# A change to a kernel

A Trainium2 kernel in raw Bass. Each change is traced through the code before it is run; then its result is given, and at the end why.

## The inputs

From the reference program:

~~~python
kernel_name = 'mk_adj_ffn_d1_adj_r2_a80c9a'
~~~

The reference program's inputs, by name, type and shape:

~~~text
x: float32 [128, 128, 128]
adj: int32 [128, 128, 128]
L0_gnn_a0: float32 [128, 1]
L0_gnn_a1: float32 [128, 1]
L0_gnn_a2: float32 [128, 1]
L0_gnn_a3: float32 [128, 1]
L0_gnn_bias: float32 [128]
L0_ffn_gate_w: float32 [128, 16]
L0_ffn_gate_b: float32 [16]
L0_ffn_w1: float32 [16, 128, 256]
L0_ffn_w2: float32 [16, 128, 256]
L0_ffn_w3: float32 [16, 256, 128]
~~~

## The kernel

This version passes the check below. Parts that the changes do not touch are left out, as marked.

~~~python
from contextlib import ExitStack
import concourse.bass as bass
from concourse import mybir
G, P, D = 128, 128, 128
E, HID = 16, 256
KINDS = 4
GB = 4
GROUPS = G // GB
EPS = 1e-5
NEG = -1.0e30
TOKENS = G * P
CAP = TOKENS + P
FULL_TILES = 2 * TOKENS // P
TILES = FULL_TILES + E - 1
DUMMY = E * CAP
XS_ROWS = DUMMY + E * P
Y_ROWS = 2 * TOKENS + 2 * E * P
ROW = D + 2
TPG = FULL_TILES // GROUPS
LAG = 5
RING = 16
YRING = 8
NEW = TPG + E - 1
LAST = TILES - (TPG * (GROUPS - 1) - (E - 1))
LIST = TILES + LAST
DEPTH = 4
ALU = mybir.AluOpType
ACT = mybir.ActivationFunctionType
# ... lines 29 to 31 left out
U32 = mybir.dt.uint32
I32 = mybir.dt.int32
X = mybir.AxisListType.X
def build(nc, x, adj, a0, a1, a2, a3, bias, gate_w, gate_b, w1, w2, w3, out):
    xs = nc.dram_tensor("dispatched", [XS_ROWS, ROW], F32, kind="Internal").ap()
    y = nc.dram_tensor("expert_rows", [Y_ROWS, D], F32, kind="Internal").ap()
    with ExitStack() as ctx:
        def sb(name, shape, dt=F32):
            return ctx.enter_context(nc.sbuf_tensor(name, shape, dt))
        def ps(name):
            return ctx.enter_context(nc.psum_tensor(name, [P, 512], F32))
        def sem(name):
            return ctx.enter_context(nc.semaphore(name))
# ... lines 45 to 49 left out
        st = sb("st", [P, 2 * GB, 6])
        mv = sb("mv", [P, 2 * GB, 2])
        ve = sb("ve", [P, 2 * GB])
# ... lines 53 to 65 left out
        lg = sb("lg", [P, GB, E])
# ... lines 67 to 81 left out
        run = sb("run", [P, E])
# ... lines 83 to 88 left out
        padx = sb("padx", [P, E, ROW])
        padi = sb("padi", [P, E], I32)
        padi2 = sb("padi2", [P, E], I32)
        pslot = sb("pslot", [P, E], U32)
# ... lines 93 to 122 left out
        gbr = sb("gbr", [P, E])
        wt = sb("wt", [P, E])
        iop = sb("iop", [P, 1])
        bE = ctx.enter_context(nc.psum_tensor("bE", [P, 2, 512], F32))
        bT, bR, bH0, bH1, bXH, bO = [ps(n) for n in ("bT", "bR", "bH0", "bH1", "bXH", "bO")]
        bH = [bH0, bH1]
        adjTp = bR[:, 0:GB * P // 2].bitcast(BF16)
        s_x = [sem(f"x_landed{b}") for b in range(2)]
        s_adj = [sem(f"adj_landed{b}") for b in range(2)]
        s_w = sem("weights_landed")
# ... lines 133 to 136 left out
        s_dummy = sem("dummy_tiles_stored")
        s_ln = sem("norm_steps")
        s_h = sem("h_written")
        s_adjb = sem("adj_cast")
        s_th = sem("h_transposed")
        s_sc = sem("h_scaled")
        s_adjT = sem("adjT_copied")
# ... lines 144 to 153 left out
        s_x1 = sem("x1_written")
        s_h2 = sem("h2_written")
        s_t2 = sem("h2_transposed")
        s_h2T = sem("h2T_copied")
        s_lg = sem("logits")
        s_rt = sem("route_steps")
# ... lines 160 to 162 left out
        s_so = sem("slot_steps")
        s_li = sem("list_steps")
        s_list = sem("list_appended")
        s_disp = [sem(f"dispatched{b}") for b in range(2)]
        s_padi = sem("pad_slots")
# ... lines 168 to 183 left out
        def wait(eng, s, count):
            if not isinstance(count, int) or count > 0:
                eng.wait_ge(s, count)
        def apart(eng):
            eng.sem_inc(s_apart, 1)
        def bc(ap, shape):
            return ap.to_broadcast(shape)
        ORDER = [("OUT", 1), ("F", 0), ("X1", 0), ("T1", 0), ("EVA", 0), ("F", 1), ("D0", 2), ("NA", 0), ("EVB", 0), ("F", 2),
                 ("D1", 2), ("NB", 0), ("EVC", 0), ("F", 3), ("D2", 2), ("MASK", 0), ("E01", 0), ("H2", 1), ("T2", 1), ("F", 4),
                 ("D3", 2), ("CP01", 0), ("H2T", 1), ("LOG", 1), ("HX", 1), ("H1", -1), ("E23", 0), ("F", 5), ("RA", 1),
                 ("F", 6), ("RB", 1), ("TANH", 0), ("PREF", 1), ("F", 7), ("ADJ", -1), ("SLOT", 1)]
        NORMS = ("X1", "NA", "NB")
        LAST_S = (TILES - 1 + DEPTH + TPG * LAG) // (2 * TPG)
        def walk(fn, s, first, last):
            for b in range(2):
                for step, back in ORDER:
                    if step == "F":
                        c = TPG * (b - LAG) + back
                        if 2 * TPG * last + c >= 0 and 2 * TPG * first + c < TILES + DEPTH:
                            fn("F", s, b, c)
                        continue
                    at = b - back
                    lo, hi = 2 * first + at, 2 * last + at
                    if hi >= 0 and lo < (GROUPS + 2 if step in NORMS else GROUPS):
                        fn(step, s + at // 2 if at // 2 else s, at % 2, None)
        LOOP = (4, GROUPS // 2 - 1)
        def program(eng, fn):
            for s in range(LOOP[0]):
                walk(fn, s, s, s)
            with eng.Fori(LOOP[0], LOOP[1]) as s:
                walk(fn, s, LOOP[0], LOOP[1] - 1)
            for s in range(LOOP[1], LAST_S + 1):
                walk(fn, s, s, s)
        def has(s, c):
            return not isinstance(s, int) or 0 <= 2 * TPG * s + c < TILES
        def tile(s, c):
            return s * (2 * TPG) + c
        def lap(s, c, ring):
            per = 2 * TPG // ring
            return s * per + (c // ring) + 1
        NORM = 14
        LI = 17
        hxv = [h[:, :].rearrange("p (c g r) -> p c g r", c=2, r=ROW) for h in hx]
        @block.sync
        def _(sp):
            x_g = x.rearrange("g p d -> p g d")
            adj_g = adj.rearrange("g i j -> i g j")
            def load_group(u, s, b):
                if isinstance(u, int) and u >= GROUPS:
                    return
                sp.dma_start(xall[:, bass.ds(u * (GB * D), GB * D)].rearrange("p (g d) -> p g d", g=GB),
                             x_g[:, bass.ds(u * GB, GB), :]).then_inc(s_x[b], 16)
                sp.dma_start(adji[b][:, :].rearrange("p (g d) -> p g d", g=GB),
                             adj_g[:, bass.ds(u * GB, GB), :]).then_inc(s_adj[b], 16)
            load_group(0, 0, 0)
            sp.dma_start(acol[:, 0:1], a0).then_inc(s_small, 16)
            sp.dma_start(acol[:, 1:2], a1).then_inc(s_small, 16)
            sp.dma_start(acol[:, 2:3], a2).then_inc(s_small, 16)
            sp.dma_start(acol[:, 3:4], a3).then_inc(s_small, 16)
            sp.dma_start(biasr[:, :], bias.rearrange("(a d) -> a d", a=1).to_broadcast([P, D])).then_inc(s_small, 16)
            sp.dma_start(gbr[:, :], gate_b.rearrange("(a d) -> a d", a=1).to_broadcast([P, E])).then_inc(s_small, 16)
            sp.dma_start(gw[:, :], gate_w).then_inc(s_small, 16)
            load_group(1, 0, 1)
            w12v = w12[:, :].rearrange("p (e w h) -> p e w h", e=E, w=2)
            sp.dma_start(w12v[:, :, 0, :], w1.rearrange("e d h -> d e h")).then_inc(s_w, 16)
            sp.dma_start(w12v[:, :, 1, :], w2.rearrange("e d h -> d e h")).then_inc(s_w, 16)
            sp.dma_start(w3s[:, :].rearrange("p (e c o) -> p e c o", e=E, c=2),
                         w3.rearrange("e (c p) o -> p e c o", c=2)).then_inc(s_w, 16)
            sp.wait_ge(s_pad0, 1)
            sp.dma_start(xs[DUMMY:DUMMY + E * P, :].rearrange("(e p) r -> p e r", p=P), padx[:, :, :]).then_inc(s_dummy, 16)
            sp.wait_ge(s_dummy, 16)
            def body(step, s, b, c):
                u = s * 2 + b
                if step == "T1" and not (isinstance(s, int) and u + 2 >= GROUPS):
                    wait(sp, s_adjb, u + 1)
                    apart(sp)
                    load_group(u + 2, s + 1, b)
                if step == "F" and has(s, c):
                    if (c + TPG * LAG) % TPG == 0:
                        if not (isinstance(s, int) and u - 2 > GROUPS):
                            wait(sp, s_list, u - 2)
                            apart(sp)
                            wait(sp, s_disp[1 - b], (s - 1 + b) * (2 * GB * 16))
                        if isinstance(s, int) and u == GROUPS + 2:
                            sp.wait_ge(s_pads, 16 * E)
                    row = sp.value_load(listR[0:1, bass.ds(tile(s, c), 1)], min_val=0, max_val=XS_ROWS - P)
                    wait(sp, s_y[c % YRING], 16 * lap(s, c - RING, YRING))
                    sp.dma_start(xg[c % RING][:, :], xs[bass.ds(row, P), :]).then_inc(s_xg[c % RING], 16)
# ... lines 272 to 286 left out
        def _(pool):
# ... lines 288 to 316 left out
            def body(step, s, b, c):
                u = s * 2 + b
                if step == "T1":
                    wait(pool, s_lk, u)
                    apart(pool)
                    nc.gpsimd.memset(sel[:, :], NEG).then_inc(s_clr, 1)
                if step in ("D0", "D1", "D2", "D3"):
                    if step == "D0":
                        pool.wait_ge(s_hx, u + 1)
                        pool.wait_ge(s_gate, u + 1)
                        apart(pool)
                    for n in range(2 * int(step[1]), 2 * int(step[1]) + 2):
                        nc.gpsimd.indirect_dma_start(
                            out=xs[:, :], out_offset=bass.IndirectOffsetOnAxis(ap=slot[b][:, n:n + 1], axis=0),
                            in_=hx[b][:, n * ROW:(n + 1) * ROW], in_offset=None).then_inc(s_disp[b], 16)
                if step == "NB" and isinstance(s, int) and u == GROUPS + 1:
                    pool.wait_ge(s_padi, 2)
                    for e in range(E):
                        nc.gpsimd.indirect_dma_start(
                            out=xs[:, :], out_offset=bass.IndirectOffsetOnAxis(ap=pslot[:, e:e + 1], axis=0),
                            in_=padx[:, e, :], in_offset=None).then_inc(s_pads, 16)
                if step == "F" and has(s, c - DEPTH):
                    o = c - DEPTH
                    wait(pool, s_yo, tile(s, o) + 1)
                    apart(pool)
                    nc.gpsimd.indirect_dma_start(
                        out=y[:, :],
                        out_offset=bass.IndirectOffsetOnAxis(ap=xg[o % RING][:, D:D + 1].bitcast(U32), axis=0),
                        in_=yo[o % YRING][:, :], in_offset=None).then_inc(s_y[o % YRING], 16)
            program(pool, body)
        @block.tensor
        def _(pe):
            pe.wait_ge(s_c, 18)
            pe.wait_ge(s_small, 16 * 7)
            def body(step, s, b, c):
                u = s * 2 + b
                if step == "T1":
                    wait(pe, s_h, u + 1)
                    wait(pe, s_x1, u)
                    for g in range(GB):
                        last = nc.tensor.transpose(bT[:, g * P:(g + 1) * P], hN[b][:, g * D:(g + 1) * D], ident[:, :])
                    last.then_inc(s_th, 1)
                    wait(pe, s_adjb, u + 1)
                    wait(pe, s_so, u * 6 - 6)
                    for g in range(GB):
                        last = nc.tensor.transpose(adjTp[:, g * P:(g + 1) * P], adjb[:, g * P:(g + 1) * P], identb[:, :])
                    last.then_inc(s_th, 1)
                if step in ("E01", "E23"):
                    wait(pe, s_sc, u + 1)
                    pair = 0 if step == "E01" else 1
                    wait(pe, s_sel, (u * 2 + pair) * KINDS)
                    for g in (2 * pair, 2 * pair + 1):
                        nc.tensor.matmul(bE[:, g % 2, :], hT[:, g * P:(g + 1) * P], sc[:, g, :, :].rearrange("p k i -> p (k i)"),
                                         start=True, stop=True).then_inc(s_e, 1)
                if step == "OUT":
                    if isinstance(s, int) and u == 0:
                        pe.wait_ge(s_bias, 8)
                    wait(pe, s_h2T, u)
                    nc.tensor.matmul(bT[:, :], ones[:, :], bias3[:, :], start=True, stop=False, skip_group_check=True)
                    wait(pe, s_al, u + 1)
                    for g in range(GB):
                        last = nc.tensor.matmul(bT[:, g * D:(g + 1) * D], al[:, g * P:(g + 1) * P], hN[b][:, g * D:(g + 1) * D],
                                                start=False, stop=True, skip_group_check=True)
                    last.then_inc(s_go, 1)
                if step == "T2":
                    wait(pe, s_h2, u + 1)
                    wait(pe, s_sc, (u + 2) if not (isinstance(s, int) and u + 1 >= GROUPS) else GROUPS)
                    for g in range(GB):
                        last = nc.tensor.transpose(bT[:, g * P:(g + 1) * P], hxv[b][:, 0, g, 0:D], ident[:, :])
                    last.then_inc(s_t2, 1)
                if step == "LOG":
                    wait(pe, s_h2T, u + 1)
                    wait(pe, s_adjT, (u + 2) if not (isinstance(s, int) and u + 1 >= GROUPS) else GROUPS)
                    for g in range(GB):
                        last = nc.tensor.matmul(bR[:, g * E:(g + 1) * E], h2T[:, g * P:(g + 1) * P], gw[:, :], start=True, stop=True)
                    last.then_inc(s_lg, 1)
                if step == "PREF":
                    wait(pe, s_rt, u * 14 + 13)
                    n = GB * E
                    nc.tensor.matmul(bR[:, n:2 * n], tri[:, :], dsp[:, :], start=True, stop=False, skip_group_check=True)
                    for g in range(1, GB):
                        nc.tensor.matmul(bR[:, n + g * E:2 * n], ones[:, :], dsp[:, 0:n - g * E], start=False, stop=(g == GB - 1),
                                         skip_group_check=True)
                    for g in range(GB):
                        last = nc.tensor.matmul(bR[:, 2 * n:2 * n + E], ones[:, :], dsp[:, g * E:(g + 1) * E],
                                                start=False, stop=(g == GB - 1), skip_group_check=True)
                    last.then_inc(s_pf, 1)
                if step == "F":
                    slot_f(s, b, c)
            def slot_f(s, b, c):
                u = s * 2 + b
                x_, h_, t_, o_ = c, c - 1, c - 3, c - DEPTH
                if isinstance(s, int) and tile(s, c) == 0:
                    pe.wait_ge(s_w, 48)
                if has(s, x_) or has(s, t_):
                    if (c + TPG * LAG) % TPG == 0 and not (isinstance(s, int) and u - 2 > GROUPS):
                        wait(pe, s_list, u - 2)
                    wait(pe, s_xh, tile(s, c))
                    last = None
                    if has(s, x_):
                        wait(pe, s_xg[x_ % RING], 16 * lap(s, x_, RING))
                        last = nc.tensor.transpose(bXH[:, 0:P], xg[x_ % RING][:, 0:D], ident[:, :])
                    if has(s, t_):
                        wait(pe, s_hid, tile(s, t_) + 1)
                        for h in range(2):
                            last = nc.tensor.transpose(bXH[:, (1 + h) * P:(2 + h) * P], hid[t_ % 2][:, h * P:(h + 1) * P], ident[:, :])
                    last.then_inc(s_tp, 1)
                if has(s, h_):
                    e = pe.value_load(listE[0:1, bass.ds(tile(s, h_), 1)], min_val=0, max_val=E - 1)
                    wait(pe, s_xh, tile(s, h_) + 1)
                    wait(pe, s_hid, tile(s, h_) - 1)
                    nc.tensor.matmul(bH[h_ % 2][:, :], xh[h_ % 2][:, 0:P], w12[:, bass.ds(e * (2 * HID), 2 * HID)],
                                     start=True, stop=True).then_inc(s_hp, 1)
                if has(s, o_):
                    e = pe.value_load(listE[0:1, bass.ds(tile(s, o_), 1)], min_val=0, max_val=E - 1)
                    wait(pe, s_xh, tile(s, c))
                    wait(pe, s_yo, tile(s, o_))
                    for h in range(2):
                        last = nc.tensor.matmul(bO[:, 0:D], xh[(c - 1) % 2][:, (1 + h) * P:(2 + h) * P],
# ... lines 436 to 439 left out
        def _(act):
            act.wait_ge(s_small, 16 * 7)
            def apply(into, u, g, n):
                return nc.scalar.activation(into, xall[:, bass.ds(u * (GB * D) + g * D, D)], ACT.Identity,
                                            bias=nmr[:, n:n + 1], scale=rs[:, n:n + 1])
            def body(step, s, b, c):
# ... lines 446 to 453 left out
                if step == "EVC":
                    nc.scalar.activation(hT[:, :], bT[:, :], ACT.Copy).then_inc(s_sc, 1)
                    wait(act, s_th, u * 2 + 2)
                    wait(act, s_mask, u)
                    nc.scalar.activation(adjT[:, :], adjTp[:, :], ACT.Copy).then_inc(s_adjT, 1)
                if step == "H2":
                    act.wait_ge(s_ln, (u + 2) * NORM + NORM)
                    wait(act, s_disp[b], s * (2 * GB * 16))
                    for g in range(GB):
                        last = apply(hxv[b][:, 0, g, 0:D], u, g, g)
                    last.then_inc(s_h2, 1)
                if step == "HX":
                    wait(act, s_h2, u + 1)
                    nc.scalar.activation(hxv[b][:, 1, :, 0:D], hxv[b][:, 0, :, 0:D], ACT.Copy).then_inc(s_hx, 1)
                if step == "H1":
                    wait(act, s_ln, u * NORM + NORM)
                    wait(act, s_go, u - 1)
                    for g in range(GB):
                        last = apply(hN[b][:, g * D:(g + 1) * D], u, g, GB + g)
                    last.then_inc(s_h, 1)
                if step == "RB":
                    wait(act, s_rt, u * 14 + 14)
                    wait(act, s_gate, u)
                    nc.scalar.activation(th[:, :], dlt[:, :], ACT.Tanh, scale=0.5).then_inc(s_gt, 1)
# ... lines 478 to 483 left out
                if step == "ADJ":
                    act.wait_ge(s_adj[b], s * 16 + 16)
                    wait(act, s_th, u * 2)
                    nc.scalar.activation(adjb[:, :], adji[b][:, :], ACT.Copy).then_inc(s_adjb, 1)
                if step == "H2T":
                    wait(act, s_t2, u + 1)
                    wait(act, s_lg, u)
                    nc.scalar.activation(h2T[:, :], bT[:, :], ACT.Copy).then_inc(s_h2T, 1)
                if step == "F":
# ... lines 493 to 522 left out
        def _(dve):
# ... lines 524 to 530 left out
            v.memset(taili[:, :], 0).then_inc(s_cv, 1)
            v.tensor_copy(padx[:, :, D:D + 1].bitcast(U32), padi[:, :]).then_inc(s_pad0, 1)
            dve.wait_ge(s_cv, 1)
            v.tensor_single_scalar(bres[:, :], biasr[:, :], 2.0, ALU.mult).then_inc(s_bias, 1)
            for i in range(3):
                dve.wait_ge(s_bias, 3 * i + 1 if i else 1)
                v.tensor_copy(bpart[:, :], bres[:, :]).then_inc(s_bias, 1)
                dve.wait_ge(s_bias, 3 * i + 2)
                v.tensor_copy(bias3[32 * i:32 * i + 1, :].rearrange("p (g d) -> p g d", g=GB),
                              bc(bpart[32 * i:32 * i + 1, None, :], [1, GB, D])).then_inc(s_bias, 1)
                if i < 2:
                    v.tensor_tensor(bres[:, :], bres[:, :], bpart[:, :], ALU.subtract).then_inc(s_bias, 1)
                dve.wait_ge(s_bias, 3 * i + (4 if i < 2 else 3))
            def norm(t, lo, hi):
                at = t * NORM
                apart(dve)
                for g in range(lo, hi):
                    last = v.bn_stats(st[:, g, :], rows(t - 2 if g < GB else t, g % GB))
                last.then_inc(s_ln, 1)
                yield
                dve.wait_ge(s_ln, at + 1)
                apart(dve)
                for g in range(lo, hi):
                    last = v.bn_aggr(mv[:, g, :], st[:, g, :])
                last.then_inc(s_ln, 1)
                yield
                V, R, T = ve[:, lo:hi], rs[:, lo:hi], nt[:, lo:hi]
                dve.wait_ge(s_ln, at + 2)
                v.tensor_single_scalar(V, mv[:, lo:hi, 1], EPS, ALU.add).then_inc(s_ln, 1)
                yield
                dve.wait_ge(s_ln, at + 3)
                wait(dve, s_h, min(t, GROUPS) if isinstance(t, int) else t)
                wait(dve, s_h2, t - 2)
                v.tensor_scalar(R.bitcast(I32), V.bitcast(I32), -0.5, 1597463007.0, ALU.mult, ALU.add).then_inc(s_ln, 1)
                yield
                for i in range(3):
                    dve.wait_ge(s_ln, at + 4 + 3 * i)
                    v.scalar_tensor_tensor(T, R, -0.5, R, ALU.mult, ALU.mult).then_inc(s_ln, 1)
                    yield
                    dve.wait_ge(s_ln, at + 5 + 3 * i)
                    v.tensor_tensor(T, T, V, ALU.mult).then_inc(s_ln, 1)
                    yield
                    dve.wait_ge(s_ln, at + 6 + 3 * i)
                    v.scalar_tensor_tensor(R, T, 1.5, R, ALU.add, ALU.mult).then_inc(s_ln, 1)
                    yield
                dve.wait_ge(s_ln, at + 13)
                v.scalar_tensor_tensor(nmr[:, lo:hi], mv[:, lo:hi, 0], -1.0, R, ALU.mult, ALU.mult).then_inc(s_ln, 1)
                yield
            def rows(u, g):
                return xall[:, bass.ds(u * (GB * D) + g * D, D)]
            def one_hot_of_max(src, m, oh, base):
                dve.wait_ge(s_rt, base)
                v.tensor_reduce(m[:, :], src[:, :, :], X, ALU.max).then_inc(s_rt, 1)
                yield
                dve.wait_ge(s_rt, base + 1)
# ... lines 586 to 596 left out
            def append(u, final):
                n = LAST if final else NEW
                at = u * LI
                wait(dve, s_so, u * 6 + 6)
                wait(dve, s_li, at)
                v.tensor_tensor(cnti[:, :], run[0:1, :], basef[:, :], ALU.subtract).then_inc(s_li, 1)
                yield
                dve.wait_ge(s_li, at + 1)
                if final:
                    v.tensor_single_scalar(cnti[:, :], cnti[:, :], P - 1, ALU.add).then_inc(s_cv, 1)
                    dve.wait_ge(s_cv, 2)
                v.tensor_single_scalar(cnth[:, :], cnti[:, :], 7, ALU.arith_shift_right).then_inc(s_li, 1)
                yield
                dve.wait_ge(s_li, at + 2)
                v.tensor_copy(full[:, :], cnth[:, :]).then_inc(s_li, 1)
                yield
                dve.wait_ge(s_li, at + 3)
                v.tensor_tensor(pre[0][:, E:2 * E], full[:, :], done[:, :], ALU.subtract).then_inc(s_li, 1)
                yield
                dve.wait_ge(s_li, at + 4)
                v.tensor_copy(new[:, :], pre[0][:, E:2 * E])
                for i in range(4):
                    d = 1 << i
                    dve.wait_ge(s_li, at + 4 + i)
                    v.tensor_tensor(pre[1 - i % 2][:, E:2 * E], pre[i % 2][:, E:2 * E], pre[i % 2][:, E - d:2 * E - d],
                                    ALU.add).then_inc(s_li, 1)
                    yield
                S = pre[0][:, E:2 * E]
                dve.wait_ge(s_li, at + 8)
                v.tensor_tensor(sx[:, :], new[:, :], S, ALU.subtract).then_inc(s_li, 1)
                v.tensor_tensor(cmp[:, 0:n, :], bc(cidx[:, 0:n, None], [1, n, E]), bc(S[:, None, :], [1, n, E]), ALU.is_ge)
                v.tensor_scalar(reg[:, E:E + 1], S[:, E - 1:E], -float(P), float(DUMMY), ALU.mult, ALU.add)
                yield
                dve.wait_ge(s_li, at + 9)
                v.tensor_tensor(sx[:, :], sx[:, :], done[:, :], ALU.add).then_inc(s_li, 1)
                yield
                dve.wait_ge(s_li, at + 10)
                v.scalar_tensor_tensor(reg[:, 0:E], sx[:, :], float(P), basef[:, :], ALU.mult, ALU.add).then_inc(s_li, 1)
                v.tensor_reduce(ek[:, 0:n], cmp[:, 0:n, :], X, ALU.add)
                yield
                dve.wait_ge(s_li, at + 11)
                v.tensor_tensor(dreg[:, :], reg[:, 1:E + 1], reg[:, 0:E], ALU.subtract).then_inc(s_li, 1)
                yield
                dve.wait_ge(s_li, at + 12)
                v.tensor_tensor(pr[:, 0:n, :], cmp[:, 0:n, :], bc(dreg[:, None, :], [1, n, E]), ALU.mult).then_inc(s_li, 1)
                yield
                dve.wait_ge(s_li, at + 13)
                v.tensor_reduce(rr[:, 0:n], pr[:, 0:n, :], X, ALU.add).then_inc(s_li, 1)
                yield
                tail = dve.value_load(taili[0:1, 0:1], min_val=0, max_val=TILES)
                v.tensor_scalar(listE[:, bass.ds(tail, n)], ek[:, 0:n], float(E - 1), None, ALU.min)
                v.tensor_copy(done[:, :], full[:, :]).then_inc(s_li, 1)
                v.tensor_tensor(tailf[:, :], tailf[:, :], S[:, E - 1:E], ALU.add).then_inc(s_li, 1)
                dve.wait_ge(s_li, at + 14)
                v.scalar_tensor_tensor(listR[:, bass.ds(tail, n)], rr[:, 0:n], reg[:, 0:1], cidx128[:, 0:n],
                                       ALU.add, ALU.add).then_inc(s_list, 1)
                yield
                dve.wait_ge(s_li, at + 16)
                v.tensor_copy(taili[:, :], tailf[:, :]).then_inc(s_li, 1)
                yield
            def select(s, b, pair):
                u = s * 2 + b
                at = (u * 2 + pair) * KINDS
                wait(dve, s_mask, u + 1)
                wait(dve, s_clr, u + 1)
                wait(dve, s_e, u * GB + 2 * pair + 2)
                into = sel[:, pair * 2 * P:(pair + 1) * 2 * P].rearrange("p (g i) -> p g i", g=2)
                for k in range(KINDS):
                    if k:
                        dve.wait_ge(s_sel, at + k)
                    apart(dve)
                    v.copy_predicated(into, mask[:, k, pair * 2 * P:(pair + 1) * 2 * P].rearrange("p (g i) -> p g i", g=2),
                                      bE[:, :, k * P:(k + 1) * P]).then_inc(s_sel, 1)
                    yield
                if pair == 1:
                    dve.wait_ge(s_sel, at + KINDS)
                    wait(dve, s_tanh, u)
                    v.scalar_tensor_tensor(lk[:, :], sel[:, :], 0.2, sel[:, :], ALU.mult, ALU.max).then_inc(s_lk, 1)
                    yield
            def route(s, b):
                u = s * 2 + b
                at = u * 14
                wait(dve, s_lg, u + 1)
                wait(dve, s_rt, at)
                v.tensor_tensor(lg[:, :, :], bR[:, 0:GB * E].rearrange("p (g e) -> p g e", g=GB),
                                bc(gbr[:, None, :], [P, GB, E]), ALU.add).then_inc(s_rt, 1)
                yield
                yield from one_hot_of_max(lg, m1, oh1, at + 1)
                dve.wait_ge(s_rt, at + 6)
                v.scalar_tensor_tensor(lg2[:, :, :], oh1[:, :, :], NEG, lg[:, :, :], ALU.mult, ALU.add).then_inc(s_rt, 1)
                yield
                yield from one_hot_of_max(lg2, m2, oh2, at + 7)
                dve.wait_ge(s_rt, at + 12)
                wait(dve, s_pf, u)
                v.tensor_tensor(dsp[:, :].rearrange("p (g e) -> p g e", g=GB), oh1[:, :, :], oh2[:, :, :], ALU.add).then_inc(s_rt, 1)
                v.tensor_tensor(dlt[:, :], m1[:, :], m2[:, :], ALU.subtract).then_inc(s_rt, 1)
                yield
            def in_turn(chains, steps=1000):
                for _ in range(steps):
                    for chain in list(chains):
                        if next(chain, chain) is chain:
                            chains.remove(chain)
            lists, norms, routes, picks = [], [], [], []
            def body(step, s, b, c):
                u = s * 2 + b
                if step == "X1":
                    if not (isinstance(s, int) and u < 2):
                        lists.append(append(u - 2, isinstance(s, int) and u - 2 == GROUPS - 1))
                    has_2 = not (isinstance(s, int) and not 0 <= u - 1 < GROUPS)
                    has_1 = not (isinstance(s, int) and u + 1 >= GROUPS)
                    if has_2:
                        dve.wait_ge(s_go, u)
                        xu = xall[:, bass.ds((u - 1) * (GB * D), GB * D)]
                        v.scalar_tensor_tensor(xu, bT[:, :], 0.5, xu, ALU.mult, ALU.add).then_inc(s_x1, 1)
                    in_turn(lists, 1)
                    if has_1:
                        dve.wait_ge(s_x[1 - b], (s + b) * 16 + 16)
                    if has_2:
                        dve.wait_ge(s_x1, u)
                    if has_1 or has_2:
                        norms.append(norm(u + 1, 0 if has_2 else GB, 2 * GB if has_1 else GB))
                        in_turn(norms, 1)
                if step == "NA":
                    both = lists + norms
                    in_turn(both, 7)
                    lists[:] = [x_ for x_ in lists if x_ in both]
                if step == "NB":
                    both = lists + norms
                    in_turn(both, 6)
                    lists[:] = [x_ for x_ in lists if x_ in both]
                    in_turn(norms)
                    if isinstance(s, int) and u == GROUPS + 1:
                        in_turn(lists)
                        dve.wait_ge(s_dummy, 16)
                        v.tensor_copy(padx[:, :, D:D + 1].bitcast(U32), padi2[:, :]).then_inc(s_padi, 1)
                        v.tensor_scalar(pslot[:, :], run[:, :], iop[:, 0:1], None, ALU.add).then_inc(s_padi, 1)
                if step == "MASK":
                    wait(dve, s_adjT, u + 1)
                    for k in range(KINDS):
                        last = v.tensor_single_scalar(mask[:, k, :], adjT[:, :], float(k + 1), ALU.is_equal)
                    last.then_inc(s_mask, 1)
                if step == "CP01":
                    in_turn([select(s, b, 0)] + lists)
                if step == "HX":
                    in_turn(lists)
                    lists.clear()
                if step == "E23":
                    picks.append(select(s, b, 1))
                if step == "RA":
                    routes.append(route(s, b))
                    in_turn(picks + routes, 4)
                if step == "RB":
                    in_turn(picks + routes)
                    picks.clear()
                    routes.clear()
                if step == "TANH":
                    in_turn(picks)
                    picks.clear()
                if step == "SLOT":
                    at = u * 6
                    wait(dve, s_disp[b], s * (2 * GB * 16))
                    v.tensor_copy(hxv[b][:, :, :, D:D + 1].rearrange("p c g r -> p (c g) r").bitcast(U32),
                                  tok[:, bass.ds(u * (2 * GB), 2 * GB)])
                    wait(dve, s_pf, u + 1)
                    v.tensor_tensor(pos[:, :, :], bR[:, GB * E:2 * GB * E].rearrange("p (g e) -> p g e", g=GB),
                                    bc(run[:, None, :], [P, GB, E]), ALU.add).then_inc(s_so, 1)
                    dve.wait_ge(s_so, at + 1)
                    v.tensor_tensor(pm[:, 0, :, :], pos[:, :, :], oh1[:, :, :], ALU.mult).then_inc(s_so, 1)
                    v.tensor_tensor(pm[:, 1, :, :], pos[:, :, :], oh2[:, :, :], ALU.mult).then_inc(s_so, 1)
                    v.tensor_tensor(run[:, :], run[:, :], bR[:, 2 * GB * E:2 * GB * E + E], ALU.add).then_inc(s_so, 1)
                    dve.wait_ge(s_so, at + 3)
                    v.tensor_reduce(slotf[:, :, :], pm[:, :, :, :], X, ALU.add).then_inc(s_so, 1)
                    wait(dve, s_gt, u + 1)
                    v.tensor_scalar(hxv[b][:, 0, :, D + 1], th[:, :], 0.5, 0.5, ALU.mult, ALU.add)
                    v.tensor_scalar(hxv[b][:, 1, :, D + 1], th[:, :], -0.5, 0.5, ALU.mult, ALU.add)
                    dve.wait_ge(s_so, at + 5)
                    v.tensor_copy(slot[b][:, :], slotf[:, :, :].rearrange("p c g -> p (c g)")).then_inc(s_so, 1)
                    dve.wait_ge(s_so, at + 6)
                    apart(dve)
                    dve.sem_inc(s_gate, 1)
# ... lines 777 to 779 left out
                        wait(dve, s_sl, tile(s, h_) + 1)
                        wait(dve, s_tp, tile(s, h_) + 2)
                        v.tensor_tensor(hid[h_ % 2][:, :], sl[h_ % 2][:, :], bH[h_ % 2][:, HID:2 * HID], ALU.mult).then_inc(s_hid, 1)
            dve.wait_ge(s_x[0], 16)
            in_turn([norm(0, GB, 2 * GB)])
            program(dve, body)
            yin = [w12[:, r * 1024:(r + 1) * 1024].rearrange("p (g c d) -> p g c d", g=GB, c=2) for r in range(4)]
            yout = [w3s[:, r * 512:(r + 1) * 512].rearrange("p (g d) -> p g d", g=GB) for r in range(4)]
            def combine(t, r):
                dve.wait_ge(s_yin[r], t * 16 + 16)
                wait(dve, s_out[r], t * 16)
                xv = xall[:, bass.ds(t * (4 * GB * D) + r * GB * D, GB * D)].rearrange("p (g d) -> p g d", g=GB)
                v.tensor_tensor(yout[r], yin[r][:, :, 0, :], yin[r][:, :, 1, :], ALU.add).then_inc(s_a1, 1)
                dve.wait_ge(s_a1, t * 4 + (r + 1))
                v.tensor_tensor(yout[r], yout[r], xv, ALU.add).then_inc(s_a2, 1)
            dve.wait_ge(s_o, TILES)
            for r in range(4):
# ... lines 797 to 800 left out
_INS = ["x", "adj", "L0_gnn_a0", "L0_gnn_a1", "L0_gnn_a2", "L0_gnn_a3", "L0_gnn_bias", "L0_ffn_gate_w", "L0_ffn_gate_b",
        "L0_ffn_w1", "L0_ffn_w2", "L0_ffn_w3"]
def kernel(**inputs):
# ... lines 804 to 809 left out
    for name in _INS:
        a = _np.ascontiguousarray(inputs[name])
        arrays[f"in_{name}"] = a
        args.append(nc.dram_tensor(f"in_{name}", a.shape, _mybir.dt.from_np(a.dtype), kind="ExternalInput").ap())
    out = nc.dram_tensor("out_x", (G, P, D), _mybir.dt.float32, kind="ExternalOutput").ap()
# ... lines 815 to 818 left out
~~~

## The check

Each version is built for the chip and then run in the instruction-level simulator with its race detector on. The run must end, and the outputs must be finite and agree with the reference within bounds. A version can fail by a data race, a semaphore race, a deadlock, NaN or inf, wrong values, a read of memory that it has not written, or a refusal by the build. The simulator fills memory that was never written with NaN and refuses most reads of bytes that still belong to an earlier tile.

## Change 1, to the kernel above

~~~diff
--- before.py
+++ after.py
@@ -17,7 +17,7 @@
 Y_ROWS = 2 * TOKENS + 2 * E * P
 ROW = D + 2
 TPG = FULL_TILES // GROUPS
-LAG = 5
+LAG = 6
 RING = 16
 YRING = 8
 NEW = TPG + E - 1
@@ -126,7 +126,7 @@
         bE = ctx.enter_context(nc.psum_tensor("bE", [P, 2, 512], F32))
         bT, bR, bH0, bH1, bXH, bO = [ps(n) for n in ("bT", "bR", "bH0", "bH1", "bXH", "bO")]
         bH = [bH0, bH1]
-        adjTp = bR[:, 0:GB * P // 2].bitcast(BF16)
+        adjTp = bR[:, GB * P // 2:GB * P].bitcast(BF16)
         s_x = [sem(f"x_landed{b}") for b in range(2)]
         s_adj = [sem(f"adj_landed{b}") for b in range(2)]
         s_w = sem("weights_landed")
@@ -188,10 +188,15 @@
             eng.sem_inc(s_apart, 1)
         def bc(ap, shape):
             return ap.to_broadcast(shape)
-        ORDER = [("OUT", 1), ("F", 0), ("X1", 0), ("T1", 0), ("EVA", 0), ("F", 1), ("D0", 2), ("NA", 0), ("EVB", 0), ("F", 2),
-                 ("D1", 2), ("NB", 0), ("EVC", 0), ("F", 3), ("D2", 2), ("MASK", 0), ("E01", 0), ("H2", 1), ("T2", 1), ("F", 4),
-                 ("D3", 2), ("CP01", 0), ("H2T", 1), ("LOG", 1), ("HX", 1), ("H1", -1), ("E23", 0), ("F", 5), ("RA", 1),
-                 ("F", 6), ("RB", 1), ("TANH", 0), ("PREF", 1), ("F", 7), ("ADJ", -1), ("SLOT", 1)]
+        ALL = 1000
+        ORDER = [("F", 0), ("T1", 0), ("EVA", 0), ("RA", 3), ("NB", 1), ("MIX", 6),
+                 ("F", 1), ("EVB", 0), ("MIX", ALL),
+                 ("F", 2), ("EVC", 0), ("GT", 3), ("MASK", 0), ("H2", 2), ("PREF", 3),
+                 ("F", 3), ("E01", 0), ("SLOT", 3), ("HX", 2),
+                 ("F", 4), ("CP01", 0), ("LIST", 3), ("MIX", 5), ("T2", 2), ("H2T", 2), ("D0", 3),
+                 ("F", 5), ("OUT", 1), ("E23", 0), ("MIX", 4), ("D1", 3),
+                 ("F", 6), ("X1", 0), ("CP23", 0), ("MIX", 5), ("H1", -1), ("LOG", 2), ("D2", 3),
+                 ("F", 7), ("LG", 2), ("NA", 0), ("MIX", ALL), ("TANH", 0), ("ADJ", -1), ("PADS", 3), ("D3", 3)]
         NORMS = ("X1", "NA", "NB")
         LAST_S = (TILES - 1 + DEPTH + TPG * LAG) // (2 * TPG)
         def walk(fn, s, first, last):
@@ -202,11 +207,14 @@
                         if 2 * TPG * last + c >= 0 and 2 * TPG * first + c < TILES + DEPTH:
                             fn("F", s, b, c)
                         continue
+                    if step == "MIX":
+                        fn("MIX", s, b, back)
+                        continue
                     at = b - back
                     lo, hi = 2 * first + at, 2 * last + at
-                    if hi >= 0 and lo < (GROUPS + 2 if step in NORMS else GROUPS):
+                    if hi >= 0 and lo < (GROUPS + 1 if step in NORMS else GROUPS):
                         fn(step, s + at // 2 if at // 2 else s, at % 2, None)
-        LOOP = (4, GROUPS // 2 - 1)
+        LOOP = (4, GROUPS // 2 - 2)
         def program(eng, fn):
             for s in range(LOOP[0]):
                 walk(fn, s, s, s)
@@ -228,14 +236,14 @@
         def _(sp):
             x_g = x.rearrange("g p d -> p g d")
             adj_g = adj.rearrange("g i j -> i g j")
-            def load_group(u, s, b):
-                if isinstance(u, int) and u >= GROUPS:
-                    return
+            def load_x(u, b):
                 sp.dma_start(xall[:, bass.ds(u * (GB * D), GB * D)].rearrange("p (g d) -> p g d", g=GB),
                              x_g[:, bass.ds(u * GB, GB), :]).then_inc(s_x[b], 16)
+            def load_adj(u, b):
                 sp.dma_start(adji[b][:, :].rearrange("p (g d) -> p g d", g=GB),
                              adj_g[:, bass.ds(u * GB, GB), :]).then_inc(s_adj[b], 16)
-            load_group(0, 0, 0)
+            load_x(0, 0)
+            load_adj(0, 0)
             sp.dma_start(acol[:, 0:1], a0).then_inc(s_small, 16)
             sp.dma_start(acol[:, 1:2], a1).then_inc(s_small, 16)
             sp.dma_start(acol[:, 2:3], a2).then_inc(s_small, 16)
@@ -243,8 +251,11 @@
             sp.dma_start(biasr[:, :], bias.rearrange("(a d) -> a d", a=1).to_broadcast([P, D])).then_inc(s_small, 16)
             sp.dma_start(gbr[:, :], gate_b.rearrange("(a d) -> a d", a=1).to_broadcast([P, E])).then_inc(s_small, 16)
             sp.dma_start(gw[:, :], gate_w).then_inc(s_small, 16)
-            load_group(1, 0, 1)
+            load_x(1, 1)
+            load_adj(1, 1)
             w12v = w12[:, :].rearrange("p (e w h) -> p e w h", e=E, w=2)
+            sp.wait_ge(s_x[0], 16)
+            load_x(2, 0)
             sp.dma_start(w12v[:, :, 0, :], w1.rearrange("e d h -> d e h")).then_inc(s_w, 16)
             sp.dma_start(w12v[:, :, 1, :], w2.rearrange("e d h -> d e h")).then_inc(s_w, 16)
             sp.dma_start(w3s[:, :].rearrange("p (e c o) -> p e c o", e=E, c=2),
@@ -254,17 +265,22 @@
             sp.wait_ge(s_dummy, 16)
             def body(step, s, b, c):
                 u = s * 2 + b
-                if step == "T1" and not (isinstance(s, int) and u + 2 >= GROUPS):
-                    wait(sp, s_adjb, u + 1)
-                    apart(sp)
-                    load_group(u + 2, s + 1, b)
+                if step == "T1":
+                    if not (isinstance(s, int) and u + 2 >= GROUPS):
+                        wait(sp, s_adjb, u + 1)
+                        apart(sp)
+                        load_adj(u + 2, b)
+                    if not (isinstance(s, int) and u + 3 >= GROUPS):
+                        wait(sp, s_x[1 - b], (s + b) * 16 + 16)
+                        apart(sp)
+                        load_x(u + 3, 1 - b)
                 if step == "F" and has(s, c):
                     if (c + TPG * LAG) % TPG == 0:
-                        if not (isinstance(s, int) and u - 2 > GROUPS):
-                            wait(sp, s_list, u - 2)
+                        if not (isinstance(s, int) and u - 3 > GROUPS):
+                            wait(sp, s_list, u - 3)
                             apart(sp)
-                            wait(sp, s_disp[1 - b], (s - 1 + b) * (2 * GB * 16))
-                        if isinstance(s, int) and u == GROUPS + 2:
+                            wait(sp, s_disp[b], (s - 1) * (2 * GB * 16))
+                        if isinstance(s, int) and u == GROUPS + 3:
                             sp.wait_ge(s_pads, 16 * E)
                     row = sp.value_load(listR[0:1, bass.ds(tile(s, c), 1)], min_val=0, max_val=XS_ROWS - P)
                     wait(sp, s_y[c % YRING], 16 * lap(s, c - RING, YRING))
@@ -329,7 +345,7 @@
                         nc.gpsimd.indirect_dma_start(
                             out=xs[:, :], out_offset=bass.IndirectOffsetOnAxis(ap=slot[b][:, n:n + 1], axis=0),
                             in_=hx[b][:, n * ROW:(n + 1) * ROW], in_offset=None).then_inc(s_disp[b], 16)
-                if step == "NB" and isinstance(s, int) and u == GROUPS + 1:
+                if step == "PADS" and isinstance(s, int) and u == GROUPS - 1:
                     pool.wait_ge(s_padi, 2)
                     for e in range(E):
                         nc.gpsimd.indirect_dma_start(
@@ -352,12 +368,13 @@
                 u = s * 2 + b
                 if step == "T1":
                     wait(pe, s_h, u + 1)
-                    wait(pe, s_x1, u)
+                    wait(pe, s_x1, u - 1)
                     for g in range(GB):
                         last = nc.tensor.transpose(bT[:, g * P:(g + 1) * P], hN[b][:, g * D:(g + 1) * D], ident[:, :])
                     last.then_inc(s_th, 1)
                     wait(pe, s_adjb, u + 1)
-                    wait(pe, s_so, u * 6 - 6)
+                    wait(pe, s_adjT, u)
+                    wait(pe, s_rt, u * 14 - 41)
                     for g in range(GB):
                         last = nc.tensor.transpose(adjTp[:, g * P:(g + 1) * P], adjb[:, g * P:(g + 1) * P], identb[:, :])
                     last.then_inc(s_th, 1)
@@ -380,18 +397,19 @@
                     last.then_inc(s_go, 1)
                 if step == "T2":
                     wait(pe, s_h2, u + 1)
-                    wait(pe, s_sc, (u + 2) if not (isinstance(s, int) and u + 1 >= GROUPS) else GROUPS)
+                    wait(pe, s_sc, (u + 3) if not (isinstance(s, int) and u + 2 >= GROUPS) else GROUPS)
                     for g in range(GB):
                         last = nc.tensor.transpose(bT[:, g * P:(g + 1) * P], hxv[b][:, 0, g, 0:D], ident[:, :])
                     last.then_inc(s_t2, 1)
                 if step == "LOG":
                     wait(pe, s_h2T, u + 1)
-                    wait(pe, s_adjT, (u + 2) if not (isinstance(s, int) and u + 1 >= GROUPS) else GROUPS)
+                    wait(pe, s_so, u * 6)
                     for g in range(GB):
                         last = nc.tensor.matmul(bR[:, g * E:(g + 1) * E], h2T[:, g * P:(g + 1) * P], gw[:, :], start=True, stop=True)
                     last.then_inc(s_lg, 1)
                 if step == "PREF":
                     wait(pe, s_rt, u * 14 + 13)
+                    wait(pe, s_adjT, (u + 4) if not (isinstance(s, int) and u + 3 >= GROUPS) else GROUPS)
                     n = GB * E
                     nc.tensor.matmul(bR[:, n:2 * n], tri[:, :], dsp[:, :], start=True, stop=False, skip_group_check=True)
                     for g in range(1, GB):
@@ -409,8 +427,8 @@
                 if isinstance(s, int) and tile(s, c) == 0:
                     pe.wait_ge(s_w, 48)
                 if has(s, x_) or has(s, t_):
-                    if (c + TPG * LAG) % TPG == 0 and not (isinstance(s, int) and u - 2 > GROUPS):
-                        wait(pe, s_list, u - 2)
+                    if (c + TPG * LAG) % TPG == 0 and not (isinstance(s, int) and u - 3 > GROUPS):
+                        wait(pe, s_list, u - 3)
                     wait(pe, s_xh, tile(s, c))
                     last = None
                     if has(s, x_):
@@ -457,7 +475,7 @@
                     wait(act, s_mask, u)
                     nc.scalar.activation(adjT[:, :], adjTp[:, :], ACT.Copy).then_inc(s_adjT, 1)
                 if step == "H2":
-                    act.wait_ge(s_ln, (u + 2) * NORM + NORM)
+                    act.wait_ge(s_ln, (u + 3) * NORM + NORM)
                     wait(act, s_disp[b], s * (2 * GB * 16))
                     for g in range(GB):
                         last = apply(hxv[b][:, 0, g, 0:D], u, g, g)
@@ -471,7 +489,7 @@
                     for g in range(GB):
                         last = apply(hN[b][:, g * D:(g + 1) * D], u, g, GB + g)
                     last.then_inc(s_h, 1)
-                if step == "RB":
+                if step == "GT":
                     wait(act, s_rt, u * 14 + 14)
                     wait(act, s_gate, u)
                     nc.scalar.activation(th[:, :], dlt[:, :], ACT.Tanh, scale=0.5).then_inc(s_gt, 1)
@@ -541,11 +559,22 @@
                 if i < 2:
                     v.tensor_tensor(bres[:, :], bres[:, :], bpart[:, :], ALU.subtract).then_inc(s_bias, 1)
                 dve.wait_ge(s_bias, 3 * i + (4 if i < 2 else 3))
-            def norm(t, lo, hi):
+            def parts(s, b):
+                u = s * 2 + b
+                x1_too = not (isinstance(s, int) and u < 1)
+                x_too = not (isinstance(s, int) and u + 2 >= GROUPS)
+                return (0 if x1_too else GB), (2 * GB if x_too else GB)
+            def norm_a(s, b):
+                lo, hi = parts(s, b)
+                t = s * 2 + b + 2
+                if hi > GB:
+                    dve.wait_ge(s_x[b], s * 16 + 32)
+                if lo == 0:
+                    dve.wait_ge(s_x1, t - 2)
                 at = t * NORM
                 apart(dve)
                 for g in range(lo, hi):
-                    last = v.bn_stats(st[:, g, :], rows(t - 2 if g < GB else t, g % GB))
+                    last = v.bn_stats(st[:, g, :], rows(t - 3 if g < GB else t, g % GB))
                 last.then_inc(s_ln, 1)
                 yield
                 dve.wait_ge(s_ln, at + 1)
@@ -554,13 +583,17 @@
                     last = v.bn_aggr(mv[:, g, :], st[:, g, :])
                 last.then_inc(s_ln, 1)
                 yield
+                dve.wait_ge(s_ln, at + 2)
+                v.tensor_single_scalar(ve[:, lo:hi], mv[:, lo:hi, 1], EPS, ALU.add).then_inc(s_ln, 1)
+                yield
+            def norm_b(s, b):
+                lo, hi = parts(s, b)
+                t = s * 2 + b + 2
+                at = t * NORM
                 V, R, T = ve[:, lo:hi], rs[:, lo:hi], nt[:, lo:hi]
-                dve.wait_ge(s_ln, at + 2)
-                v.tensor_single_scalar(V, mv[:, lo:hi, 1], EPS, ALU.add).then_inc(s_ln, 1)
-                yield
                 dve.wait_ge(s_ln, at + 3)
                 wait(dve, s_h, min(t, GROUPS) if isinstance(t, int) else t)
-                wait(dve, s_h2, t - 2)
+                wait(dve, s_h2, t - 3)
                 v.tensor_scalar(R.bitcast(I32), V.bitcast(I32), -0.5, 1597463007.0, ALU.mult, ALU.add).then_inc(s_ln, 1)
                 yield
                 for i in range(3):
@@ -676,11 +709,6 @@
             def route(s, b):
                 u = s * 2 + b
                 at = u * 14
-                wait(dve, s_lg, u + 1)
-                wait(dve, s_rt, at)
-                v.tensor_tensor(lg[:, :, :], bR[:, 0:GB * E].rearrange("p (g e) -> p g e", g=GB),
-                                bc(gbr[:, None, :], [P, GB, E]), ALU.add).then_inc(s_rt, 1)
-                yield
                 yield from one_hot_of_max(lg, m1, oh1, at + 1)
                 dve.wait_ge(s_rt, at + 6)
                 v.scalar_tensor_tensor(lg2[:, :, :], oh1[:, :, :], NEG, lg[:, :, :], ALU.mult, ALU.add).then_inc(s_rt, 1)
@@ -696,62 +724,43 @@
                     for chain in list(chains):
                         if next(chain, chain) is chain:
                             chains.remove(chain)
-            lists, norms, routes, picks = [], [], [], []
+            chains = []
             def body(step, s, b, c):
                 u = s * 2 + b
+                if step == "MIX":
+                    in_turn(chains, c)
                 if step == "X1":
-                    if not (isinstance(s, int) and u < 2):
-                        lists.append(append(u - 2, isinstance(s, int) and u - 2 == GROUPS - 1))
-                    has_2 = not (isinstance(s, int) and not 0 <= u - 1 < GROUPS)
-                    has_1 = not (isinstance(s, int) and u + 1 >= GROUPS)
-                    if has_2:
+                    lo, hi = parts(s, b)
+                    if lo == 0:
                         dve.wait_ge(s_go, u)
                         xu = xall[:, bass.ds((u - 1) * (GB * D), GB * D)]
                         v.scalar_tensor_tensor(xu, bT[:, :], 0.5, xu, ALU.mult, ALU.add).then_inc(s_x1, 1)
-                    in_turn(lists, 1)
-                    if has_1:
-                        dve.wait_ge(s_x[1 - b], (s + b) * 16 + 16)
-                    if has_2:
-                        dve.wait_ge(s_x1, u)
-                    if has_1 or has_2:
-                        norms.append(norm(u + 1, 0 if has_2 else GB, 2 * GB if has_1 else GB))
-                        in_turn(norms, 1)
-                if step == "NA":
-                    both = lists + norms
-                    in_turn(both, 7)
-                    lists[:] = [x_ for x_ in lists if x_ in both]
-                if step == "NB":
-                    both = lists + norms
-                    in_turn(both, 6)
-                    lists[:] = [x_ for x_ in lists if x_ in both]
-                    in_turn(norms)
-                    if isinstance(s, int) and u == GROUPS + 1:
-                        in_turn(lists)
-                        dve.wait_ge(s_dummy, 16)
-                        v.tensor_copy(padx[:, :, D:D + 1].bitcast(U32), padi2[:, :]).then_inc(s_padi, 1)
-                        v.tensor_scalar(pslot[:, :], run[:, :], iop[:, 0:1], None, ALU.add).then_inc(s_padi, 1)
+                if step == "NA" and parts(s, b)[1] > parts(s, b)[0]:
+                    chains.append(norm_a(s, b))
+                if step == "NB" and parts(s, b)[1] > parts(s, b)[0]:
+                    chains.append(norm_b(s, b))
+                if step == "RA":
+                    chains.append(route(s, b))
+                if step == "LG":
+                    wait(dve, s_lg, u + 1)
+                    wait(dve, s_rt, u * 14)
+                    v.tensor_tensor(lg[:, :, :], bR[:, 0:GB * E].rearrange("p (g e) -> p g e", g=GB),
+                                    bc(gbr[:, None, :], [P, GB, E]), ALU.add).then_inc(s_rt, 1)
+                if step == "CP01":
+                    chains.append(select(s, b, 0))
+                if step == "CP23":
+                    chains.append(select(s, b, 1))
+                if step == "LIST":
+                    chains.append(append(u, isinstance(s, int) and u == GROUPS - 1))
+                if step == "PADS" and isinstance(s, int) and u == GROUPS - 1:
+                    dve.wait_ge(s_dummy, 16)
+                    v.tensor_copy(padx[:, :, D:D + 1].bitcast(U32), padi2[:, :]).then_inc(s_padi, 1)
+                    v.tensor_scalar(pslot[:, :], run[:, :], iop[:, 0:1], None, ALU.add).then_inc(s_padi, 1)
                 if step == "MASK":
                     wait(dve, s_adjT, u + 1)
                     for k in range(KINDS):
                         last = v.tensor_single_scalar(mask[:, k, :], adjT[:, :], float(k + 1), ALU.is_equal)
                     last.then_inc(s_mask, 1)
-                if step == "CP01":
-                    in_turn([select(s, b, 0)] + lists)
-                if step == "HX":
-                    in_turn(lists)
-                    lists.clear()
-                if step == "E23":
-                    picks.append(select(s, b, 1))
-                if step == "RA":
-                    routes.append(route(s, b))
-                    in_turn(picks + routes, 4)
-                if step == "RB":
-                    in_turn(picks + routes)
-                    picks.clear()
-                    routes.clear()
-                if step == "TANH":
-                    in_turn(picks)
-                    picks.clear()
                 if step == "SLOT":
                     at = u * 6
                     wait(dve, s_disp[b], s * (2 * GB * 16))
@@ -780,8 +789,9 @@
                         wait(dve, s_sl, tile(s, h_) + 1)
                         wait(dve, s_tp, tile(s, h_) + 2)
                         v.tensor_tensor(hid[h_ % 2][:, :], sl[h_ % 2][:, :], bH[h_ % 2][:, HID:2 * HID], ALU.mult).then_inc(s_hid, 1)
-            dve.wait_ge(s_x[0], 16)
-            in_turn([norm(0, GB, 2 * GB)])
+            for b in range(2):
+                in_turn([norm_a(-1, b)])
+                in_turn([norm_b(-1, b)])
             program(dve, body)
             yin = [w12[:, r * 1024:(r + 1) * 1024].rearrange("p (g c d) -> p g c d", g=GB, c=2) for r in range(4)]
             yout = [w3s[:, r * 512:(r + 1) * 512].rearrange("p (g d) -> p g d", g=GB) for r in range(4)]
~~~

### Trace

1. The hunks, in order.
   - `LAG` 5→6.
   - `adjTp` moves to fp32 columns 256:512 of bank `bR`.
   - `ORDER` is rewritten, with `MIX` entries. `NORMS` is bounded by `GROUPS + 1`, and `LOOP` is (4, 14).
   - SP: x and adj loads are split, and x runs one group further ahead. The `s_list`, `s_disp` and `s_pads` waits shift.
   - Pool: the pad scatter moves to `PADS`.
   - PE: new counts in `T1`, `T2`, `LOG`, `PREF` and `slot_f`.
   - ACT: `H2` count, and `RB` becomes `GT`.
   - DVE: `norm` is split into `norm_a`/`norm_b`, `LG` leaves `route`, one `chains` list replaces four, and there is a new prologue.

2. Constants: GROUPS=32, TPG=8, TILES=271. `LAST_S` = (270+4+48)//16 = 20, so slots run 0..41. The last `F` works on 274 = 8·34+2, in slot 40. In the Fori, u is 8..27. `F` reaches tiles 16..175, so `has` being True for symbolic `s` is right, including c-DEPTH=12. Tile 0 falls in slot 6, an integer slot, so `s_w` is still waited. -48 mod 16 is 0, so the ring indices still line up.

3. Does the list hold enough tiles? `("LIST", 3)` runs `append(u-3)` in slot u. The wait `s_list, u - 3` covers groups 0..u-4. Whole tiles available are at least 8(u-3)-15 = 8u-39, and the slot reads entries up to 8u-41. `append(u-3)` writes from a tail of at least 8u-39, above every entry being read. At u=35 the wait is 32, the final append; before it 233 tiles are sure, and slot 34 ends at tile 231.

4. Dispatch: slot u needs group u-4. `wait(sp, s_disp[b], (s - 1) * (2 * GB * 16))`: groups of parity b up to u-4 number s-1, each giving 128. The other parity, group u-5, was waited in slot u-1. Group u-2 adds to the same semaphore only after `SLOT` has waited for u-4's full count, so no foreign increment fills it. Slots 34 and 35 wait 16·128 each, which is all of both parities.

5. x loads: x0, x1, then x2 after `sp.wait_ge(s_x[0], 16)`. `T1` at u=0 waits `s_x[1]` 16 and loads x3. At u=1 it waits `s_x[0]` 32 and loads x4. `norm_a` at u waits `s_x[b], s * 16 + 32`, which is group u+2, loaded at SP's slot u-1. The Fori's last u=27 loads x30; slot 28 loads x31; slot 29 is guarded. The Trainium skill's DMA page says two DMAs in flight on one semaphore can satisfy a wait early. Each load here follows the full count of its predecessor on that semaphore.

6. Norm counts: `norm_a` gives 3 and `norm_b` gives 1+9+1=11, so 14 in all. Prologue: (-1,0) is t=0 and (-1,1) is t=1, both with lo=GB, hi=2GB, waiting `s_x[b]` 16. `norm_b` at t=1 waits `s_h` 1, which needs H1 of group 0. `("H1", -1)` in slot 0 makes group 1, so group 0 comes from ACT's left-out prologue; `T1` at u=0 needs it too (`s_h, u + 1`). Its H1 waits `s_ln` 14, met by t=0.
   Middle, slot 10: `norm_b` has t=11 and waits `s_h` 11 (H1(10), slot 9) and `s_h2` 8 (H2(7), slot 9). H2(8) waits (8+3)·14+14=168, exactly t=11's end, and its rows are t-3=8. H1(11) waits 168 as well.
   End: H2(31) waits 35·14=490, t=34. That is `norm_a` at u=32, allowed by `GROUPS + 1`, with `norm_b` in slot 33. H2(31) follows it there.

7. Bank `bT` per slot, in the printed lines: T1(u), EVC, T2(u-2), H2T, OUT(u-1), X1.
   - T1 waits `s_x1, u - 1`, the read made in slot u-1.
   - T2 waits `s_sc` (u-2)+3=u+1, this slot's EVC.
   - OUT at argument u-1 waits `s_h2T` u-1, and H2T(u-2) brings that count.
   - X1 waits `s_go, u`.
   At slot 32 no T1 stands between X1(31) and T2(30). T2(30) waits `s_h2` 31; H2(30) waits t=33, whose `norm_a` waits `s_x1` 31. Slot 33 closes likewise through `s_x1` 32.

8. Bank `bR`: can ACT's read of `adjTp` meet a PE write or DVE read? The PSUM page of the Trainium skill counts any two engines in one bank and quadrant as a collision, disjoint columns included.
   - T1(u) waits `s_adjT, u` and `s_rt` (u-3)·14+1, the `LG` read of u-3. SLOT(u-4) is covered because LOG(u-3) waited `s_so` (u-3)·6.
   - PREF(u-3) waits `s_adjT` u+1, so ACT's read is finished before `start=True` clears the bank's bits. `s_rt`+13 keeps it behind `LG`.
   - SLOT(u-3) reads after `s_pf`; LOG(u-2) waits `s_so` (u-2)·6; `LG` reads after `s_lg`.
   - ACT's next read needs T1(u+1), which waits that `LG`: (u+1)·14-41 = (u-2)·14+1.
   First trips: T1(3) waits `s_rt` 1, LG(0) of slot 2. Tail: PREF(29..31) wait 32. The view is 256 fp32 words, 512 bf16 columns, even runs at word boundaries, as the 2-byte transpose rule wants.

9. Does accumulation in PREF survive? The first matmul clears the whole bank's bits, and later ones with `start=False` add on set columns; at 2n:2n+E the first of the four overwrites and the other three add. No other `bR` write falls between them in PE's queue.

10. Route: LG 1, two one-hots of 5, lg2 1, dsp and dlt 2, so 14. `LG` waits `s_rt, u * 14`. `dlt` is rewritten by route(u-3) in slot u, while its reader GT(u-4) ended before SLOT(u-4) passed `wait(dve, s_gt, u + 1)`. Does `th` get overwritten early? GT waits `s_gate, u`, raised after SLOT's reads. The body of `one_hot_of_max` is partly left out; its printed bases are unchanged.

11. Chains: CP01 has 4 yields inside MIX 5, so E23's `s_sel` (2u+1)·4 is met before DVE reaches F5. CP23 has 5 yields in the next MIX 5 and waits `s_e` 4u+4, from E23 ahead of F6. `append` has 16 yields, emptied by the closing `MIX, ALL`, so no generator crosses the Fori edge. The next SLOT writes `run` only after `cnti`'s read of it is known complete, through DVE's own `dve.wait_ge(s_li, at + 1)`.

12. `hx`: H2(u-2) waits parity-b dispatches through u-4, which Pool made by slot u-1. T2(u-4) read the same buffer; ACT's own H2T(u-4) waited `s_t2`. D0(u-3) waits `s_hx` and `s_gate` u-2, from HX in slot u-1 and SLOT in slot u. H1(u+1) overwrites the `hN` that OUT(u-1) read: its wait is `s_go` u.

13. Is there a cycle? Slot-u edges: T1←LG of slot u-1; EVC←T1; PREF←EVC and route; SLOT←PREF and GT; LOG←SLOT and H2T; X1←OUT←`s_al` of the previous TANH; H1←OUT; TANH←CP23; D←SLOT. Each source stands earlier in `ORDER` or in an earlier slot. F first in a slot waits `s_list` from slot u-1. `MIX` on other engines matches no printed branch. The left-out ACT `EVA`/`EVB`/`TANH` and `F` lines are unchanged.

14. Pads: `PADS` at argument 31 falls in slot 34 on DVE and Pool. `run` is final there (SLOT waited `s_so` at+6). Pad rows start past each expert's last row, apart from D3's rows. SP waits `s_pads` at u=35, before the first tile that can be partial.

15. Weighing: no fault was found. The riskiest access is ACT's read of `adjTp` in the bank that also carries the route data. It is closed by `wait(pe, s_adjT, (u + 4) ...)` in PREF and `wait(pe, s_rt, u * 14 - 41)` in T1. What remains is risk in left-out lines. The forecast is a pass.

Verdict before the run: it passes the check (chance of passing: 87 in 100).

### Result

The version passed the check.

## Why change 1 passed

A near version failed with a data race:

~~~text
PsumBankConflict: PSUM bank conflict (core 0): DVE READ(bR) and the earlier PE WRITE(bR) both use PSUM bank 3, partitions 0-31, and nothing orders them: the earlier instruction is PE instruction #62 and engine DVE is only synchronized with PE instructions through #54.
Prior Instruction I-3576 :  PE Matmult out=[dt.bfloat16@bR_set+896:[[1024, 128], [1, 128]]] in=[dt.bfloat16@identb_set:[[128, 128], [1, 128]], dt.bfloat16@adjb_set+384:[[512, 128], [1, 128]]] start_tensor_calc=True stop_tensor_calc=True is_transpose=True tile_size=(128, 128) tile_position=(0, 0)  update:S[h_transposed]++1
[cut]
~~~

From that version to this one (the hunks that bear on the fault; 2 others are left out):

~~~diff
--- before.py
+++ after.py
@@ -197,5 +197,5 @@
                  ("F", 5), ("OUT", 1), ("E23", 0), ("MIX", 4), ("D1", 3),
                  ("F", 6), ("X1", 0), ("CP23", 0), ("MIX", 5), ("H1", -1), ("LOG", 2), ("D2", 3),
-                 ("F", 7), ("NA", 0), ("MIX", ALL), ("TANH", 0), ("ADJ", -1), ("PADS", 3), ("D3", 3)]
+                 ("F", 7), ("LG", 2), ("NA", 0), ("MIX", ALL), ("TANH", 0), ("ADJ", -1), ("PADS", 3), ("D3", 3)]
         NORMS = ("X1", "NA", "NB")
         LAST_S = (TILES - 1 + DEPTH + TPG * LAG) // (2 * TPG)
@@ -375,4 +375,5 @@
                     wait(pe, s_adjb, u + 1)
                     wait(pe, s_adjT, u)
+                    wait(pe, s_rt, u * 14 - 41)
                     for g in range(GB):
                         last = nc.tensor.transpose(adjTp[:, g * P:(g + 1) * P], adjb[:, g * P:(g + 1) * P], identb[:, :])
@@ -709,9 +710,4 @@
                 u = s * 2 + b
                 at = u * 14
-                wait(dve, s_lg, u + 1)
-                wait(dve, s_rt, at)
-                v.tensor_tensor(lg[:, :, :], bR[:, 0:GB * E].rearrange("p (g e) -> p g e", g=GB),
-                                bc(gbr[:, None, :], [P, GB, E]), ALU.add).then_inc(s_rt, 1)
-                yield
                 yield from one_hot_of_max(lg, m1, oh1, at + 1)
                 dve.wait_ge(s_rt, at + 6)
@@ -746,4 +742,9 @@
                 if step == "RA":
                     chains.append(route(s, b))
+                if step == "LG":
+                    wait(dve, s_lg, u + 1)
+                    wait(dve, s_rt, u * 14)
+                    v.tensor_tensor(lg[:, :, :], bR[:, 0:GB * E].rearrange("p (g e) -> p g e", g=GB),
+                                    bc(gbr[:, None, :], [P, GB, E]), ALU.add).then_inc(s_rt, 1)
                 if step == "CP01":
                     chains.append(select(s, b, 0))
~~~

The place most easily broken is bank `bR`: it holds the transposed adjacency in columns 256 to 511, and the logits and prefix sums below. The PSUM page's rule is that no two engines may be in one bank and quadrant together, disjoint columns included; the message enforces it.

In the near version, `route` for group u-3 read the logits in slot u, after PE's `T1` of that slot. DVE's only wait on PE was `wait(dve, s_lg, u + 1)`, and `T1` waited for no such read.

PE's program fits the message. Slots 0, 1 and 2 issue 12, 17 and 25 instructions, so #54 is the last `LOG` matmul of group 0. The 8 transposes of slot 3's `T1` end at #62. Its output offset, 896 = 512 + 3·128, is the last adjacency transpose. The read is therefore the logits read for group 0, which knows PE only through #54.

This version reads the logits in step `LG`, right after that group's `LOG` in the same slot. `wait(pe, s_rt, u * 14 - 41)` holds the adjacency transposes back: it equals (u-3)·14 + 1, the increment of that read. For slot 3 it is 1. The read now comes before the transposes, so moving it and adding the wait work together.

The trace in hindsight. The forecast was right. Step 8 decided it: it counted `T1(3) waits s_rt 1, LG(0) of slot 2`, the edge the near version lacks. Step 8 does not treat slot 2, where no `PREF` exists: there `LOG` follows ACT's adjacency copy through `s_h2T`, since ACT's queue is strict FIFO. Step 6 rested on ACT's left-out prologue for the first `H1`. Step 10 rested on the partly left-out `one_hot_of_max`, and step 13 on unseen ACT lines. The passing run settles these doubts for the simulator only; the chip is not run.

To carry over. When steps are reordered around a PSUM bank shared by several engines, check for each read that the next writer of any column of the bank is held behind that read, for instance by a wait for its own increment or for a later compute increment of the reading engine, as `LOG` is through `s_h2T`. The reader's wait on its producer orders nothing against later writes.
